# A change to a kernel

A Trainium2 kernel in raw Bass. Each change is traced through the code before it is run; then its result is given, and at the end why.

## The inputs

From the reference program:

~~~python
kernel_name = 'mk_conv_preact_d2_conv_nchw256_r2_c597e8'
~~~

The reference program's inputs, by name, type and shape:

~~~text
x: float32 [4, 128, 112, 112]
L0_conv_ln_gamma: float32 [128]
L0_conv_ln_beta: float32 [128]
L0_conv_w_qkv: float32 [384, 128]
L0_conv_b_qkv: float32 [384]
L0_conv_w_out: float32 [128, 128]
L0_conv_b_out: float32 [128]
L1_conv_Wqkv: float32 [128, 384]
L1_conv_bqkv: float32 [384]
L1_conv_dw_w: float32 [128, 1, 3, 3]
L1_conv_dw_b: float32 [128]
L1_conv_Wproj: float32 [128, 128]
L1_conv_bproj: float32 [128]
L1_conv_bn1_g: float32 [128]
L1_conv_bn1_b: float32 [128]
L1_conv_bn1_m: float32 [128]
L1_conv_bn1_v: float32 [128]
L1_conv_alpha1: float32 [1]
L1_conv_Wfc1: float32 [128, 1024]
L1_conv_bfc1: float32 [1024]
L1_conv_Wfc2: float32 [1024, 128]
L1_conv_bfc2: float32 [128]
L1_conv_bn2_g: float32 [128]
L1_conv_bn2_b: float32 [128]
L1_conv_bn2_m: float32 [128]
L1_conv_bn2_v: float32 [128]
L1_conv_alpha2: float32 [1]
~~~

## The kernel

This version passes the check below. Parts that the changes do not touch are left out, as marked.

~~~python
from contextlib import ExitStack
import numpy as np
import concourse.bass as bass
from concourse import mybir
F32 = mybir.dt.float32
BF16 = mybir.dt.bfloat16
ALU = mybir.AluOpType
ACT = mybir.ActivationFunctionType
AX = mybir.AxisListType
P = 128
NIMG, C, H, W = 4, 128, 112, 112
HW = H * W
WIN, NH, HD = 8, 8, 16
STRIP_ROWS = WIN
STRIPS = H // STRIP_ROWS
STRIP = STRIP_ROWS * W
GROUP_PAIRS = (4, 3)
GROUP_FIRST = (0, 4)
GROUPS = 2 * STRIPS
QUADS = 4
VCOLS = 2 * (HD + 1)
BLOCK_ROWS = 4
BLOCK = BLOCK_ROWS * W
BLOCKS = H // BLOCK_ROWS
CM = 1024
NF = CM // P
QW = W + 2
KV_TILES = STRIP // P
KV_CHUNKS = ((0, 2), (2, 2), (4, 2), (6, 1))
# ... lines 30 to 47 stand in the diff
        cm = sb("cm", [P, len(CMATS), P])
        w1 = sb("w1", [P, CM])
        w2 = sb("w2", [P, NF, P])
# ... lines 51 to 57 stand in the diff
        mv = sb("mv", [P, 2])
        gmv = sb("gmv", [P, 2])
        gdev = sb("gdev", [P, 2])
# ... lines 61 to 67 stand in the diff
        def wmat(name):
            return wm[:, WMATS.index(name), :]
        def cmat(name):
            return cm[:, CMATS.index(name), :]
        PAR = ["bq_s", "bk_lo", "bk_hi", "s1", "B1", "cb", "s2", "B2", "r1", "r2"]
        def par_(name):
            k = PAR.index(name)
            return par[:, k:k + 1]
        stack_b = ExitStack()
        xg = sb("xg", [P, 2, 512], F32, stack_b)
        lnst = sb("lnst", [P, 2, 4, 6], F32, stack_b)
        lnmv = sb("lnmv", [P, 2, 4, 2], F32, stack_b)
        lnve = sb("lnve", [P, 2, 4], F32, stack_b)
# ... lines 81 to 92 stand in the diff
        ob = sb("ob", [P, 2, 512], F32, stack_b)
        stack_b.close()
# ... lines 95 to 98 left out
        krel = sb("krel", [P, 2, 2, P], F32, stack_c)
        tb = sb("tb", [P, BLOCK], F32, stack_c)
# ... lines 101 to 106 stand in the diff
        bank = [ctx.enter_context(nc.psum_tensor(f"bank{n}", [P, 512], F32)) for n in range(8)]
        consts_loaded = sem("consts_loaded")
        x_loaded = sem("x_loaded")
        ones_set = sem("ones_set")
        waits_passed = sem("waits_passed")
        consts_cast = sem("consts_cast")
# ... lines 113 to 130 left out
        lnrs_ready = sem("lnrs_ready")
        xc_ready = sem("xc_ready")
        xnt_mm = sem("xnt_mm")
        xn_ready = sem("xn_ready")
        q_mm = sem("q_mm")
        q_ready = sem("q_ready")
        k_mm = sem("k_mm")
        k_ready = sem("k_ready")
        v_mm = sem("v_mm")
        v_ready = sem("v_ready")
        qk16_ready = sem("qk16_ready")
        smax_mm = sem("smax_mm")
        max_ready = sem("max_ready")
        mt_mm = sem("mt_mm")
        mt_ready = sem("mt_ready")
        st_mm = sem("st_mm")
        prob_ready = sem("prob_ready")
        pv_mm = sem("pv_mm")
        rden_ready = sem("rden_ready")
        oh_ready = sem("oh_ready")
        ot_mm = sem("ot_mm")
        ot_ready = sem("ot_ready")
        out_mm = sem("out_mm")
        ob_ready = sem("ob_ready")
        x1_ready = sem("x1_ready")
# ... lines 156 to 158 left out
        lq_ready = sem("lq_ready")
# ... lines 160 to 177 left out
        NCONST = 8
        def windows(s, gg):
            w0, n = 2 * GROUP_FIRST[gg], 2 * GROUP_PAIRS[gg]
            a = ximg[:, bass.ds(s * STRIP, STRIP)]
            return a.rearrange("p (r w c) -> p w r c", r=WIN, w=W // WIN)[:, w0:w0 + n]
# ... lines 183 to 200 stand in the diff
                    step(i * BLOCKS + s * 2 + bb, s, s * 2 + bb, bb,
                         isinstance(s, int) and s == STRIPS - 1 and bb == 1)
            strip(0)
            with eng.Fori(1, STRIPS - 1) as s:
                strip(s)
            strip(STRIPS - 1)
        def hold(eng):
            eng.sem_inc(waits_passed, 1)
        block = ctx.enter_context(nc.Block())
# ... lines 210 to 217 stand in the diff
            def store(i, b, bb, B):
                sp.wait_ge(y_ready, B + 1)
                sp.dma_start(out_d[bass.ds(i, 1), :, bass.ds(b * BLOCK, BLOCK)].rearrange("a p n -> p (a n)"),
                             yb[:, bb, :]).then_inc(y_stored[bb], 16)
            with sp.Fori(0, NIMG - 1) as i:
                def strip(s, last):
                    for bb in range(2):
                        store(i, s * 2 + bb, bb, i * BLOCKS + s * 2 + bb)
                    if last:
                        for bb in range(2):
                            sp.wait_ge(y_stored[bb], (i + 1) * (16 * STRIPS))
                    sp.dma_start(ximg[:, bass.ds(s * STRIP, STRIP)],
                                 x_d[bass.ds(i + 1, 1), :, bass.ds(s * STRIP, STRIP)]
                                 .rearrange("a p n -> p (a n)")).then_inc(x_loaded, 16)
                with sp.Fori(0, STRIPS - 1) as s:
                    strip(s, False)
                strip(STRIPS - 1, True)
            with sp.Fori(0, STRIPS) as s:
                for bb in range(2):
                    store(NIMG - 1, s * 2 + bb, bb, (NIMG - 1) * BLOCKS + s * 2 + bb)
            for bb in range(2):
                sp.wait_ge(y_stored[bb], 16 * NIMG * STRIPS)
        @block.gpsimd
        def _(pool):
            g = nc.gpsimd
# ... lines 243 to 249 stand in the diff
            def gn_coef(n):
                pool.wait_ge(gvar_ready, n + 1)
                hold(pool)
                g.tensor_tensor(gcoef[:, 0:1], gdev[:, 1:2], neghalf[:, 0:1], ALU.pow).then_inc(grs_ready, 1)
                pool.wait_ge(grs_ready, n + 1)
                hold(pool)
                g.tensor_scalar(gcoef[:, 1:2], gmv[:, 0:1], -1.0, gcoef[:, 0:1], ALU.mult, ALU.mult)\
                    .then_inc(gcoef_ready, 1)
            def ln_rstd(G, gg):
                n = GROUP_PAIRS[gg]
                pool.wait_ge(lnmv_ready, G + 1)
                hold(pool)
                g.tensor_scalar_add(lnve[:, gg, 0:n], lnmv[:, gg, 0:n, 1], LN_EPS).then_inc(lnve_ready, 1)
# ... lines 263 to 295 stand in the diff
                g.memset(qv[:, 0:1, :], 0.0)
                g.memset(qv[:, H + 1:H + 2, :], 0.0)
# ... lines 298 to 301 left out
        def _(act):
            a = nc.scalar
            act.wait_ge(par_ready, 1)
            def xn_evac(G, gg):
                n = P * GROUP_PAIRS[gg]
                act.wait_ge(xnt_mm, G + 1)
                a.activation(xn[:, gg, 0:n], bank[5][:, 0:n], ACT.Identity, bias=v("beta"),
                             scale=v("gamma")).then_inc(xn_ready, 1)
# ... lines 310 to 354 stand in the diff
                group_loop(act, i, step, prologue, epilogue)
                act.wait_ge(pad_ready, i + 1)
                def krel_evac(K, cc, n):
                    act.wait_ge(kv_ready, K + 1)
                    a.activation(krel[:, cc % 2, 0:n, :], kv[:, cc % 2, 0:n, 0, :], ACT.Relu)\
                        .then_inc(krel_ready, 1)
                def strip_c(s, first):
                    for bb in range(2):
                        B = i * BLOCKS + s * 2 + bb
                        act.wait_ge(lq_mm, B + 1)
# ... lines 365 to 371 stand in the diff
                            act.wait_ge(ctx_mm, K - 1)
                        krel_evac(K, cc, n)
                strip_c(0, True)
                with act.Fori(1, STRIPS) as s:
                    strip_c(s, False)
                act.wait_ge(mtap_mm, i + 1)
                for t in range(3):
                    m = a.activation(mtap[:, 3 * t:3 * t + 3, :],
                                     bank[t][:, 0:3 * P].rearrange("p (t o) -> p t o", o=P), ACT.Copy)
                m.then_inc(mtap_ready, 1)
                def step_d(B, s, b, bb, last):
                    for j in range(NF):
                        act.wait_ge(h_mm, B * NF + j + 1)
                        a.activation(hb[:, j, :], bank[j % 4][:, 0:BLOCK], ACT.Gelu,
                                     bias=fc1b[:, j:j + 1]).then_inc(h_ready, 1)
                block_loop(act, i, step_d)
# ... lines 388 to 396 stand in the diff
            d.tensor_tensor(par_("bk_lo"), v("bk"), v("mask_lo"), ALU.mult)
# ... lines 398 to 404 stand in the diff
                    d.memset(vx[64 * s:64 * s + 64, b, :, :, c:c + 1], 1.0)
            dve.wait_ge(par_chain, 2)
            d.tensor_tensor(par_("r1"), par_("r1"), v("g1"), ALU.mult)
            d.tensor_tensor(par_("r2"), par_("r2"), v("g2"), ALU.mult).then_inc(par_chain, 1)
            dve.wait_ge(par_chain, 3)
            d.tensor_tensor(par_("B1"), v("m1"), par_("r1"), ALU.mult)
            d.tensor_tensor(par_("B2"), v("m2"), par_("r2"), ALU.mult)
            d.tensor_tensor(par_("s1"), par_("r1"), v("a1"), ALU.add)
            d.tensor_tensor(par_("s2"), par_("r2"), v("a2"), ALU.add).then_inc(par_chain, 1)
            dve.wait_ge(par_chain, 4)
            d.tensor_tensor(par_("B1"), v("b1"), par_("B1"), ALU.subtract)
            d.tensor_tensor(par_("B2"), v("b2"), par_("B2"), ALU.subtract)
            dve.wait_ge(cb_mm, 1)
            d.tensor_tensor(par_("cb"), bank[7][:, 0:1], v("bproj"), ALU.add).then_inc(par_ready, 1)
            dve.wait_ge(par_ready, 1)
            def group_norm(n):
                dve.wait_ge(gst_ready, n + 1)
                hold(dve)
# ... lines 423 to 428 left out
                d.tensor_tensor(gdev[:, 0:1], gdev[:, 0:1], gdev[:, 0:1], ALU.mult).then_inc(gdev_ready, 1)
                dve.wait_ge(gvar_mm, n + 1)
                d.scalar_tensor_tensor(gdev[:, 1:2], bank[7][:, 2:3], GN_EPS, gmv[:, 1:2], ALU.add,
                                       ALU.add).then_inc(gvar_ready, 1)
            def gn_apply(G, s, gg):
                d.tensor_scalar(by_window(xg[:, gg, :], gg), windows(s, gg), gcoef[:, 0:1],
                                gcoef[:, 1:2], ALU.mult, ALU.add).then_inc(xg_ready, 1)
            def ln_stats(G, gg):
# ... lines 437 to 443 stand in the diff
                for t in range(n):
                    m = d.bn_aggr(lnmv[:, gg, t, :], lnst[:, gg, t, :])
                m.then_inc(lnmv_ready, 1)
            def ln_norm(G, gg):
# ... lines 448 to 503 stand in the diff
                for h in range(2):
# ... lines 505 to 527 stand in the diff
                hold(dve)
                with dve.Fori(0, GROUPS) as h:
                    d.bn_stats(gstats[:, bass.ds(h, 1), :].rearrange("p a c -> p (a c)"),
# ... lines 531 to 534 left out
                hold(dve)
                group_loop(dve, i, step, prologue, epilogue)
                group_norm(i * 2 + 1)
                dve.wait_ge(gcoef_ready, i * 2 + 2)
                hold(dve)
                def norm_strip(s, sp):
                    d.tensor_scalar(tst[:, sp, :], ximg[:, bass.ds(s * STRIP, STRIP)], gcoef[:, 0:1],
                                    gcoef[:, 1:2], ALU.mult, ALU.add).then_inc(tst_ready, 1)
                def strip_c(s, first):
                    for cc, (_, n) in enumerate(KV_CHUNKS):
                        K = (i * STRIPS + s) * len(KV_CHUNKS) + cc
                        dve.wait_ge(kv_mm, K + 1)
                        if not (first and cc < 2):
                            dve.wait_ge(ctx_mm, K - 1)
                        src = bank[2 + cc % 2][:, 0:2 * P * n].rearrange("p (t c) -> p t c", c=2 * P)
                        bias = cm[:, CMATS.index("bias_lk"):CMATS.index("bias_lk") + 2, :]\
                            .rearrange("p (a b) c -> p a (b c)", a=1).to_broadcast([P, n, 2 * P])
                        d.tensor_tensor(kv[:, cc % 2, 0:n].rearrange("p t b c -> p t (b c)"), src, bias,
                                        ALU.add).then_inc(kv_ready, 1)
# ... lines 554 to 565 left out
                dve.wait_ge(ctx_mm, (i + 1) * (STRIPS * len(KV_CHUNKS)))
                d.tensor_tensor(ctxt[:], bank[6][:, 0:P], cmat("cmask"), ALU.mult).then_inc(ctxt_ready, 1)
                def mix(B, b, bb):
                    d.tensor_scalar(tb[:], ximg[:, bass.ds(b * BLOCK, BLOCK)], gcoef[:, 0:1],
                                    gcoef[:, 1:2], ALU.mult, ALU.add).then_inc(tb_ready, 1)
                    dve.wait_ge(tb_ready, B + 1)
                    dve.wait_ge(conv_mm, B + 1)
                    d.scalar_tensor_tensor(zb[:], bank[4 + bb][:, 0:BLOCK], par_("cb"), tb[:], ALU.add,
                                           ALU.add).then_inc(zb_ready, 1)
                    dve.wait_ge(zb_ready, B + 1)
                    d.tensor_scalar(t1[:, bb, :], zb[:], par_("s1"), par_("B1"), ALU.mult, ALU.add)\
                        .then_inc(t1_ready, 1)
                def step_d(B, s, b, bb, last):
                    if not last:
                        mix(B + 1, b + 1, 1 - bb)
                    dve.wait_ge(ff_mm, B + 1)
                    d.scalar_tensor_tensor(z2[:], bank[6 + bb][:, 0:BLOCK], v("bfc2"), t1[:, bb, :],
                                           ALU.add, ALU.add).then_inc(z2_ready, 1)
                    dve.wait_ge(z2_ready, B + 1)
                    d.tensor_scalar(z3[:], z2[:], par_("s2"), par_("B2"), ALU.mult, ALU.add)\
                        .then_inc(t2_ready, 1)
                    if not (isinstance(b, int) and b < 2):
                        dve.wait_ge(y_stored[bb], (i * STRIPS + s) * 16)
                    dve.wait_ge(t2_ready, B + 1)
                    d.tensor_tensor(yb[:, bb, :], z3[:], ximg[:, bass.ds(b * BLOCK, BLOCK)],
                                    ALU.add).then_inc(y_ready, 1)
                mix(i * BLOCKS, 0, 0)
                block_loop(dve, i, step_d)
        @block.tensor
# ... lines 595 to 601 stand in the diff
                pe.wait_ge(gmv_ready, n + 1)
                mm(bank[7][:, 0:2], cmat("gmat"), mv[:], start=True, stop=True).then_inc(gmean_mm, 1)
                pe.wait_ge(gdev_ready, n + 1)
                mm(bank[7][:, 2:3], cmat("gmat"), gdev[:, 0:1], start=True, stop=True).then_inc(gvar_mm, 1)
# ... lines 606 to 714 stand in the diff
                group_loop(pe, i, step, prologue, epilogue)
                group_norm(i * 2 + 1)
                pe.wait_ge(ob_ready, (i + 1) * GROUPS)
                def lq(s, sp, bb):
                    B = i * BLOCKS + s * 2 + bb
                    mm(bank[4 + bb][:, 0:BLOCK], wmat("lwq"), tst[:, sp, bb * BLOCK:(bb + 1) * BLOCK],
                       start=True, stop=True).then_inc(lq_mm, 1)
                def lkv(sp, cc):
                    t0, n = KV_CHUNKS[cc]
                    for t in range(n):
                        m = mm(bank[2 + cc % 2][:, 2 * P * t:2 * P * t + 2 * P],
                               tst[:, sp, P * (t0 + t):P * (t0 + t) + P],
# ... lines 727 to 729 left out
                def context(K, cc, first=False, last=False):
# ... lines 731 to 736 left out
                def strip_c(s, sp, first):
                    K0 = (i * STRIPS + s) * len(KV_CHUNKS)
                    pe.wait_ge(tst_ready, i * STRIPS + s + 1)
                    for bb in range(2):
                        if not first:
                            pe.wait_ge(lq_ready, i * BLOCKS + s * 2 + bb - 1)
# ... lines 743 to 764 left out
                pe.wait_ge(lq_ready, (i + 1) * BLOCKS)
                pe.wait_ge(mtap_ready, i + 1)
                def conv(B, b, bb):
                    for t, (dy, dx) in enumerate(TAPS):
                        src = qimg[:, bass.ds(b * (BLOCK_ROWS * QW) + dy * QW, BLOCK_ROWS * QW)]\
# ... lines 770 to 772 left out
                def fc1(B, bb, j):
                    pe.wait_ge(h_ready, B * NF + j - 3) if j >= 4 else None
                    mm(bank[j % 4][:, 0:BLOCK], w1[:, P * j:P * j + P], t1[:, bb, :], start=True,
                       stop=True).then_inc(h_mm, 1)
                def fc2(B, bb, j):
                    pe.wait_ge(h_ready, B * NF + j + 1)
                    m = mm(bank[6 + bb][:, 0:BLOCK], w2[:, j, :], hb[:, j, :], start=(j == 0),
# ... lines 780 to 783 left out
                def step_d(B, s, b, bb, last):
# ... lines 785 to 789 left out
                    if not last:
                        conv(B + 1, b + 1, 1 - bb)
                    for j in range(NF - LAG, NF):
# ... lines 793 to 799 stand in the diff
    grp = np.arange(P) // (C // 32)
# ... lines 801 to 810 stand in the diff
    import concourse.bacc as _bacc
    from concourse.bass_utils import run_bass_kernel_spmd as _run
    a = {k: np.asarray(t) for k, t in inputs.items()}
    eye, gmat, cmask, sel, mask_lo, mask_hi = _constants()
    o = _HEAD_ORDER
    wqkv, bqkv = a["L0_conv_w_qkv"], a["L0_conv_b_qkv"]
    lw, lb = a["L1_conv_Wqkv"], a["L1_conv_bqkv"]
    col = {
        "gamma": a["L0_conv_ln_gamma"], "beta": a["L0_conv_ln_beta"], "bq": bqkv[0:C][o],
        "bk": bqkv[C:2 * C][o], "bout": a["L0_conv_b_out"], "dwb": a["L1_conv_dw_b"],
        "bproj": a["L1_conv_bproj"], "g1": a["L1_conv_bn1_g"], "b1": a["L1_conv_bn1_b"],
        "m1": a["L1_conv_bn1_m"], "v1": a["L1_conv_bn1_v"], "a1": np.broadcast_to(a["L1_conv_alpha1"], (C,)),
# ... lines 823 to 838 stand in the diff
        "x_in": a["x"].reshape(NIMG, C, HW),
        "vec_in": vec,
        "fc1b_in": a["L1_conv_bfc1"].reshape(NF, P).T,
        "dw_in": a["L1_conv_dw_w"].reshape(C, 9),
        "wm_in": np.stack([wmats[n] for n in WMATS], axis=1),
# ... lines 844 to 849 stand in the diff
    args = [nc.dram_tensor(k, t.shape, mybir.dt.from_np(t.dtype), kind="ExternalInput").ap()
            for k, t in arrays.items()]
    args.append(nc.dram_tensor("y_out", (NIMG, C, HW), F32, kind="ExternalOutput").ap())
    build(nc, *args)
    r = _run(nc, [arrays], core_ids=[0])
    return r.results[0]["y_out"].reshape(NIMG, C, H, W)
~~~

## The check

Each version is built for the chip and then run in the instruction-level simulator with its race detector on. The run must end, and the outputs must be finite and agree with the reference within bounds. A version can fail by a data race, a semaphore race, a deadlock, NaN or inf, wrong values, a read of memory that it has not written, or a refusal by the build. The simulator fills memory that was never written with NaN and refuses most reads of bytes that still belong to an earlier tile.

## Change 1, to the kernel above

~~~diff
--- before.py
+++ after.py
@@ -30,18 +30,18 @@
 TAPS = [(dy, dx) for dy in range(3) for dx in range(3)]
 GN_EPS, LN_EPS, BN_EPS = 1e-5, 1e-5, 1e-5
 VEC = ["gamma", "beta", "bq", "bk", "bout", "dwb", "bproj", "g1", "b1", "m1", "v1", "a1", "bfc2",
-       "g2", "b2", "m2", "v2", "a2", "mask_lo", "mask_hi"]
+       "g2", "b2", "m2", "v2", "a2", "mask_lo", "mask_hi", "bv", "blq"]
 NVEC = len(VEC)
 WMATS = ["wq", "wk", "wv", "wout", "lwq", "lwk", "lwv", "wproj"]
-CMATS = ["ident", "gmat", "cmask", "sel", "bias_v", "bias_lk", "bias_lv"]
-def build(nc, x_d, vec_d, fc1b_d, dw_d, wm_d, cm_d, w1_d, w2_d, out_d):
+CMATS = ["ident", "gmat", "cmask", "bias_lk", "bias_lv"]
+def build(nc, x_d, vec_d, fc1b_d, dw_d, wm_d, cm_d, w1_d, w2_d, sel_d, out_d):
     with ExitStack() as ctx:
         def sb(name, shape, dt=F32, stack=ctx):
             return stack.enter_context(nc.sbuf_tensor(name, shape, dt))
         def sem(name):
             return ctx.enter_context(nc.semaphore(name))
         ximg = sb("ximg", [P, HW])
-        vec = sb("vec", [P, NVEC + 1])
+        vec = sb("vec", [P, NVEC])
         fc1b = sb("fc1b", [P, NF])
         dw = sb("dw", [P, 9])
         wm = sb("wm", [P, len(WMATS), P])
@@ -51,7 +51,7 @@
         wp9 = sb("wp9", [P, 9, P])
         mtap = sb("mtap", [P, 9, P])
         ident16 = sb("ident16", [P, P], BF16)
-        sel16 = sb("sel16", [P, P], BF16)
+        sel16 = sb("sel16", [32, 16, P], BF16)
         neghalf = sb("neghalf", [P, 4])
         par = sb("par", [P, 16])
         gstats = sb("gstats", [P, GROUPS, 6])
@@ -61,7 +61,8 @@
         gcoef = sb("gcoef", [P, 4])
         ctxt = sb("ctxt", [P, P])
         vx = sb("vx", [P, 2, 8, QUADS, VCOLS])
-        mx = sb("mx", [P, 2, 4, QUADS, 32], BF16)
+        qbd = sb("qbd", [P, 2, 8, QUADS, 64])
+        mx = sb("mx", [P, 2, 32], BF16)
         def v(name, n=1):
             k = VEC.index(name)
             return vec[:, k:k + n]
@@ -81,12 +82,11 @@
         lnrs = sb("lnrs", [P, 2, 4], F32, stack_b)
         xc = sb("xc", [P, 2, 512], F32, stack_b)
         xn = sb("xn", [P, 2, 512], F32, stack_b)
-        qh = sb("qh", [P, 2, 512], F32, stack_b)
         kx = sb("kx", [P, 2, 8, 2, 64], F32, stack_b)
-        q16 = sb("q16", [P, 2, 512], BF16, stack_b)
+        q16 = sb("q16", [P, 2, 8, QUADS, 64], BF16, stack_b)
         k16 = sb("k16", [P, 2, 8, 2, 64], BF16, stack_b)
-        mt16 = sb("mt16", [P, 2, 512], BF16, stack_b)
-        prob = sb("prob", [P, QUADS, 512], F32, stack_b)
+        mt16 = sb("mt16", [32, 2, P], BF16, stack_b)
+        prob = sb("prob", [P, 8, QUADS, 64], F32, stack_b)
         rden = sb("rden", [P, 2, 4, 8], F32, stack_b)
         oh = sb("oh", [P, 2, 512], F32, stack_b)
         ot = sb("ot", [P, 2, 512], F32, stack_b)
@@ -101,6 +101,7 @@
         zb = sb("zb", [P, BLOCK], F32, stack_c)
         t1 = sb("t1", [P, 2, BLOCK], F32, stack_c)
         hb = sb("hb", [P, NF, BLOCK], F32, stack_c)
+        sel_f = hb[0:32, :, :].rearrange("p a b -> p (a b)")[:, 0:16 * P]
         z2 = sb("z2", [P, BLOCK], F32, stack_c)
         z3 = sb("z3", [P, BLOCK], F32, stack_c)
         yb = sb("yb", [P, 2, BLOCK], F32, stack_c)
@@ -183,18 +184,18 @@
         def by_window(t, gg):
             n = 2 * GROUP_PAIRS[gg]
             return t[:, 0:64 * n].rearrange("p (w r c) -> p w r c", r=WIN, c=WIN)
-        def group_loop(eng, i, step, prologue=None, epilogue=None):
-            if prologue:
-                prologue(i * GROUPS)
-            for gg in range(2):
-                step(i * GROUPS + gg, 0, gg, gg == 0, False)
+        def group_loop(eng, i, step, prologue, epilogue):
+            prologue(i * GROUPS)
+            def strip(s, g0):
+                for gg in range(2):
+                    def near(k, g=g0 + gg if g0 is not None else None):
+                        return g is None or 0 <= g + k < GROUPS
+                    step(i * GROUPS + s * 2 + gg, s, gg, near)
+            strip(0, 0)
             with eng.Fori(1, STRIPS - 1) as s:
-                for gg in range(2):
-                    step(i * GROUPS + s * 2 + gg, s, gg, False, False)
-            for gg in range(2):
-                step(i * GROUPS + 2 * (STRIPS - 1) + gg, STRIPS - 1, gg, False, gg == 1)
-            if epilogue:
-                epilogue(i * GROUPS)
+                strip(s, None)
+            strip(STRIPS - 1, GROUPS - 2)
+            epilogue(i * GROUPS)
         def block_loop(eng, i, step):
             def strip(s):
                 for bb in range(2):
@@ -210,8 +211,8 @@
         @block.sync
         def _(sp):
             for dst, src in ((vec, vec_d), (fc1b, fc1b_d), (dw, dw_d), (wm, wm_d), (cm, cm_d),
-                             (w1, w1_d), (w2, w2_d)):
-                sp.dma_start(dst[:], src).then_inc(consts_loaded, 16)
+                             (w1, w1_d), (w2, w2_d), (sel_f, sel_d)):
+                sp.dma_start(dst[:] if dst is not sel_f else sel_f, src).then_inc(consts_loaded, 16)
             for s in range(STRIPS):
                 sp.dma_start(ximg[:, s * STRIP:(s + 1) * STRIP],
                              x_d[0, :, s * STRIP:(s + 1) * STRIP]).then_inc(x_loaded, 16)
@@ -243,7 +244,8 @@
             g.memset(neghalf[:], -0.5).then_inc(ones_set, 1)
             g.memset(vx[:], 0.0).then_inc(ones_set, 1)
             g.memset(mx[:], 0.0).then_inc(ones_set, 1)
-            pool.wait_ge(ones_set, 3)
+            g.memset(qbd[:], 0.0).then_inc(ones_set, 1)
+            pool.wait_ge(ones_set, 4)
             pool.wait_ge(par_sq, 2)
             g.tensor_tensor(par_("r1"), par_("s1"), neghalf[:, 0:1], ALU.pow).then_inc(par_chain, 1)
             g.tensor_tensor(par_("r2"), par_("s2"), neghalf[:, 0:1], ALU.pow).then_inc(par_chain, 1)
@@ -263,33 +265,25 @@
                 pool.wait_ge(lnve_ready, G + 1)
                 g.tensor_tensor(lnrs[:, gg, 0:n], lnve[:, gg, 0:n], neghalf[:, 0:n], ALU.pow)\
                     .then_inc(lnrs_ready, 1)
-            def cast_qk(G, gg):
-                n = GROUP_PAIRS[gg]
-                pool.wait_ge(q_ready, G + 1)
-                hold(pool)
-                g.tensor_copy(q16[:, gg, 0:P * n], qh[:, gg, 0:P * n])
-                pool.wait_ge(k_ready, G + 1)
-                hold(pool)
-                g.tensor_copy(k16[:, gg, 0:2 * n], kx[:, gg, 0:2 * n]).then_inc(qk16_ready, 1)
             def prologue(G):
                 ln_rstd(G, 0)
-                cast_qk(G, 0)
+                ln_rstd(G + 1, 1)
             def residual(G, s, gg):
                 pool.wait_ge(ob_ready, G + 1)
                 hold(pool)
                 xw = windows(s, gg)
                 g.tensor_tensor(xw, xw, by_window(ob[:, gg, :], gg), ALU.add).then_inc(x1_ready, 1)
-            def step(G, s, gg, first, last):
-                if not last:
-                    ln_rstd(G + 1, 1 - gg)
-                if not first:
-                    residual(G - 1, *((s - 1, 1) if gg == 0 else (s, 0)))
-                if not last:
-                    cast_qk(G + 1, 1 - gg)
+            def step(G, s, gg, near):
+                if near(-2):
+                    residual(G - 2, s - 1, gg)
+                if near(2):
+                    ln_rstd(G + 2, gg)
+            def epilogue(G0):
+                for gg in range(2):
+                    residual(G0 + GROUPS - 2 + gg, STRIPS - 1, gg)
             with pool.Fori(0, NIMG) as i:
                 gn_coef(i * 2)
-                group_loop(pool, i, step, prologue,
-                           lambda G0: residual(G0 + GROUPS - 1, STRIPS - 1, 1))
+                group_loop(pool, i, step, prologue, epilogue)
                 pool.wait_ge(x1_ready, (i + 1) * GROUPS)
                 hold(pool)
                 qv = qimg[:].rearrange("p (r c) -> p r c", c=QW)
@@ -310,45 +304,52 @@
             def qk_evac(G, gg):
                 n = P * GROUP_PAIRS[gg]
                 act.wait_ge(q_mm, G + 1)
-                a.activation(qh[:, gg, 0:n], bank[5][:, 0:n], ACT.Identity, bias=par_("bq_s"),
-                             scale=float(HD) ** -0.5).then_inc(q_ready, 1)
+                for j in range(QUADS):
+                    r = slice(32 * j, 32 * j + 32)
+                    m = a.activation(qbd[r, gg, 0:n // 64, j, :],
+                                     bank[4][r, 0:n].rearrange("p (w q) -> p w q", q=64), ACT.Identity,
+                                     bias=par_("bq_s")[r], scale=float(HD) ** -0.5)
+                m.then_inc(q_ready, 1)
                 act.wait_ge(k_mm, G + 1)
-                kp = bank[4][:, 0:n].rearrange("p (w k) -> p w k", k=64)
+                kp = bank[5][:, 0:n].rearrange("p (w k) -> p w k", k=64)
                 a.activation(kx[:, gg, 0:n // 64, 0, :], kp, ACT.Identity, bias=par_("bk_lo"),
                              scale=v("mask_lo"))
                 a.activation(kx[:, gg, 0:n // 64, 1, :], kp, ACT.Identity, bias=par_("bk_hi"),
                              scale=v("mask_hi")).then_inc(k_ready, 1)
-            def exps(G, gg, first):
-                n = P * GROUP_PAIRS[gg]
-                if not first:
-                    act.wait_ge(pv_mm, G)
-                act.wait_ge(st_mm, G + 1)
-                for j in range(QUADS):
-                    e = a.activation(prob[:, j, 0:n], bank[j][:, 0:n], ACT.Exp)
-                e.then_inc(prob_ready, 1)
+            def exps(G, gg):
+                for b in range(GROUP_PAIRS[gg]):
+                    if b % 2 == 0:
+                        act.wait_ge(st_mm, G * 2 + 1 + b // 2)
+                    m = a.activation(prob[:, 2 * b:2 * b + 2].rearrange("p w j q -> p (w j q)"), bank[b][:],
+                                     ACT.Exp)
+                m.then_inc(prob_ready, 1)
             def ot_evac(G, gg):
                 n = P * GROUP_PAIRS[gg]
                 act.wait_ge(ot_mm, G + 1)
-                a.activation(ot[:, gg, 0:n], bank[5][:, 0:n], ACT.Copy).then_inc(ot_ready, 1)
+                a.activation(ot[:, gg, 0:n], bank[4][:, 0:n], ACT.Identity, bias=v("bv")).then_inc(ot_ready, 1)
             def ob_evac(G, gg):
                 n = P * GROUP_PAIRS[gg]
                 act.wait_ge(out_mm, G + 1)
-                a.activation(ob[:, gg, 0:n], bank[4][:, 0:n], ACT.Identity, bias=v("bout"))\
+                a.activation(ob[:, gg, 0:n], bank[5][:, 0:n], ACT.Identity, bias=v("bout"))\
                     .then_inc(ob_ready, 1)
             def prologue(G):
                 xn_evac(G, 0)
                 qk_evac(G, 0)
-            def step(G, s, gg, first, last):
-                if not first:
+                xn_evac(G + 1, 1)
+            def step(G, s, gg, near):
+                if near(-2):
+                    act.wait_ge(lnrs_ready, G + 1)
+                    ob_evac(G - 2, gg)
+                if near(1):
+                    qk_evac(G + 1, 1 - gg)
+                exps(G, gg)
+                if near(2):
+                    xn_evac(G + 2, gg)
+                if near(-1):
                     ot_evac(G - 1, 1 - gg)
-                if not last:
-                    xn_evac(G + 1, 1 - gg)
-                exps(G, gg, first)
-                if not first:
-                    ob_evac(G - 1, 1 - gg)
-                if not last:
-                    qk_evac(G + 1, 1 - gg)
             def epilogue(G0):
+                act.wait_ge(x1_ready, G0 + GROUPS - 2)
+                ob_evac(G0 + GROUPS - 2, 0)
                 ot_evac(G0 + GROUPS - 1, 1)
                 ob_evac(G0 + GROUPS - 1, 1)
             with act.Fori(0, NIMG) as i:
@@ -365,7 +366,7 @@
                         rows = qimg[:, bass.ds((s * 2 + bb) * (BLOCK_ROWS * QW) + QW, BLOCK_ROWS * QW)]
                         a.activation(rows.rearrange("p (r c) -> p r c", c=QW)[:, :, 1:W + 1],
                                      bank[4 + bb][:, 0:BLOCK].rearrange("p (r c) -> p r c", c=W),
-                                     ACT.Relu, bias=vec[:, NVEC:NVEC + 1]).then_inc(lq_ready, 1)
+                                     ACT.Relu, bias=v("blq")).then_inc(lq_ready, 1)
                     for cc, (_, n) in enumerate(KV_CHUNKS):
                         K = (i * STRIPS + s) * len(KV_CHUNKS) + cc
                         if not (first and cc < 2):
@@ -388,9 +389,9 @@
         @block.vector
         def _(dve):
             d = nc.vector
-            dve.wait_ge(consts_loaded, 16 * 7)
+            dve.wait_ge(consts_loaded, 16 * NCONST)
             d.tensor_copy(ident16[:], cmat("ident"))
-            d.tensor_copy(sel16[:], cmat("sel")).then_inc(consts_cast, 1)
+            d.tensor_copy(sel16[:].rearrange("p a b -> p (a b)"), sel_f).then_inc(consts_cast, 1)
             for t in range(9):
                 d.tensor_scalar(wp9[:, t, :], wmat("wproj"), dw[:, t:t + 1], None, ALU.mult)
             d.tensor_scalar(par_("bq_s"), v("bq"), float(HD) ** -0.5, None, ALU.mult)
@@ -398,7 +399,7 @@
             d.tensor_tensor(par_("bk_hi"), v("bk"), v("mask_hi"), ALU.mult)
             d.tensor_scalar(par_("s1"), v("v1"), BN_EPS, None, ALU.add).then_inc(par_sq, 1)
             d.tensor_scalar(par_("s2"), v("v2"), BN_EPS, None, ALU.add).then_inc(par_sq, 1)
-            dve.wait_ge(ones_set, 3)
+            dve.wait_ge(ones_set, 4)
             for s in range(2):
                 c = (HD + 1) * s + HD
                 for b in range(2):
@@ -437,7 +438,7 @@
                 n = GROUP_PAIRS[gg]
                 dve.wait_ge(xt_mm, G + 1)
                 for t in range(n):
-                    m = d.bn_stats(lnst[:, gg, t, :], bank[4][:, P * t:P * t + P])
+                    m = d.bn_stats(lnst[:, gg, t, :], bank[5][:, P * t:P * t + P])
                 m.then_inc(lnst_ready, 1)
                 dve.wait_ge(lnst_ready, G + 1)
                 hold(dve)
@@ -448,56 +449,51 @@
                 n = GROUP_PAIRS[gg]
                 dve.wait_ge(lnrs_ready, G + 1)
                 for t in range(n):
-                    m = d.tensor_scalar(xc[:, gg, P * t:P * t + P], bank[4][:, P * t:P * t + P],
+                    m = d.tensor_scalar(xc[:, gg, P * t:P * t + P], bank[5][:, P * t:P * t + P],
                                         lnmv[:, gg, t, 0:1], lnrs[:, gg, t:t + 1], ALU.subtract, ALU.mult)
                 m.then_inc(xc_ready, 1)
             def v_evac(G, gg):
                 n = GROUP_PAIRS[gg]
                 dve.wait_ge(v_mm, G + 1)
                 for w2 in range(2):
-                    rows = slice(64 * w2, 64 * w2 + 64)
                     for s in range(2):
-                        src = bank[5][rows, 0:P * n].rearrange("p (t j s d) -> p t j s d", j=QUADS, s=2,
-                                                               d=HD)[:, :, :, s, :]
-                        bias = cmat("bias_v")[rows].rearrange("p (t j s d) -> p t j s d", t=1, j=QUADS, s=2,
-                                                              d=HD)[:, :, :, s, :]
+                        src = bank[4][64 * w2:64 * w2 + 64, 0:P * n]\
+                            .rearrange("p (t j s d) -> p t j s d", j=QUADS, s=2, d=HD)[:, :, :, s, :]
                         dst = vx[64 * s:64 * s + 64, gg, w2:2 * n:2, :, (HD + 1) * s:(HD + 1) * s + HD]
-                        m = d.tensor_tensor(dst, src, bias.to_broadcast([64, n, QUADS, HD]), ALU.add)
+                        m = d.tensor_copy(dst, src)
                 m.then_inc(v_ready, 1)
+            def cast_qk(G, gg):
+                n = GROUP_PAIRS[gg]
+                dve.wait_ge(q_ready, G + 1)
+                d.tensor_copy(q16[:, gg, 0:2 * n], qbd[:, gg, 0:2 * n])
+                dve.wait_ge(k_ready, G + 1)
+                d.tensor_copy(k16[:, gg, 0:2 * n], kx[:, gg, 0:2 * n]).then_inc(qk16_ready, 1)
             def maxima(G, gg):
-                n = GROUP_PAIRS[gg]
                 dve.wait_ge(smax_mm, G + 1)
-                for j in range(QUADS):
-                    m = d.tensor_reduce(mx[:, gg, 0:n, j, 0:2],
-                                        bank[j][:, 0:P * n].rearrange("p (t s k) -> p t s k", s=2, k=64),
-                                        AX.X, ALU.max)
+                for b in range(GROUP_PAIRS[gg]):
+                    m = d.tensor_reduce(mx[:, gg, 8 * b:8 * b + 8],
+                                        bank[b][:].rearrange("p (e k) -> p e k", k=64), AX.X, ALU.max)
                 m.then_inc(max_ready, 1)
             def mt_evac(G, gg):
-                n = P * GROUP_PAIRS[gg]
                 dve.wait_ge(mt_mm, G + 1)
-                d.tensor_copy(mt16[:, gg, 0:n], bank[4][:, 0:n // 2].bitcast(BF16)).then_inc(mt_ready, 1)
-            def normalise(G, gg):
-                n = GROUP_PAIRS[gg]
-                dve.wait_ge(pv_mm, G + 1)
-                def part(h):
-                    k = min(2, n - 2 * h)
-                    return k, bank[6 + h][:, 0:k * QUADS * VCOLS].rearrange("p (t e c) -> p t e c", e=8, c=HD + 1)
-                for h in range(2):
-                    k, src = part(h)
-                    m = d.reciprocal(rden[:, gg, 2 * h:2 * h + k, :], src[:, :, :, HD])
-                m.then_inc(rden_ready, 1)
-                dve.wait_ge(rden_ready, G + 1)
-                for h in range(2):
-                    k, src = part(h)
-                    r = rden[:, gg, 2 * h:2 * h + k, :].unsqueeze(3).to_broadcast([P, k, 8, HD])
-                    dst = oh[:, gg, 2 * P * h:2 * P * h + P * k].rearrange("p (t e c) -> p t e c", e=8, c=HD)
-                    m = d.tensor_tensor(dst, src[:, :, :, 0:HD], r, ALU.mult)
-                m.then_inc(oh_ready, 1)
+                d.tensor_copy(mt16[:, gg, :], bank[4][0:32, 0:64].bitcast(BF16)).then_inc(mt_ready, 1)
+            def normalise(G, gg, h):
+                k = min(2, GROUP_PAIRS[gg] - 2 * h)
+                dve.wait_ge(pv_mm, G * 2 + 1 + h)
+                src = bank[6 + h][:, 0:k * QUADS * VCOLS].rearrange("p (t e c) -> p t e c", e=8, c=HD + 1)
+                d.reciprocal(rden[:, gg, 2 * h:2 * h + k, :], src[:, :, :, HD]).then_inc(rden_ready, 1)
+                dve.wait_ge(rden_ready, G * 2 + 1 + h)
+                r = rden[:, gg, 2 * h:2 * h + k, :].unsqueeze(3).to_broadcast([P, k, 8, HD])
+                dst = oh[:, gg, 2 * P * h:2 * P * h + P * k].rearrange("p (t e c) -> p t e c", e=8, c=HD)
+                d.tensor_tensor(dst, src[:, :, :, 0:HD], r, ALU.mult).then_inc(oh_ready, 1)
             def prologue(G):
                 gn_apply(G, 0, 0)
                 gn_apply(G + 1, 0, 1)
                 ln_stats(G, 0)
                 ln_norm(G, 0)
+                ln_stats(G + 1, 1)
+                cast_qk(G, 0)
+                ln_norm(G + 1, 1)
                 v_evac(G, 0)
             def strip_stats(s, G):
                 dve.wait_ge(x1_ready, G)
@@ -505,23 +501,28 @@
                     src = ximg[:, bass.ds(s * STRIP + h * BLOCK, BLOCK)]
                     m = d.bn_stats(gstats[:, bass.ds(s * 2 + h, 1), :].rearrange("p a c -> p (a c)"), src)
                 return m
-            def step(G, s, gg, first, last):
-                if not last:
-                    ln_stats(G + 1, 1 - gg)
+            def step(G, s, gg, near):
+                if near(2):
+                    gn_apply(G + 2, s + 1, gg)
                 maxima(G, gg)
-                if not last:
-                    ln_norm(G + 1, 1 - gg)
-                if not first:
-                    normalise(G - 1, 1 - gg)
+                if near(-1):
+                    normalise(G - 1, 1 - gg, 0)
                 mt_evac(G, gg)
-                if not last:
+                if near(-1):
+                    normalise(G - 1, 1 - gg, 1)
+                if near(2):
+                    ln_stats(G + 2, gg)
+                if near(1):
+                    cast_qk(G + 1, 1 - gg)
+                if near(2):
+                    ln_norm(G + 2, gg)
+                if near(1):
                     v_evac(G + 1, 1 - gg)
-                if gg == 1 and not (isinstance(s, int) and s == 0):
+                if gg == 1 and near(-2):
                     strip_stats(s - 1, G - 1)
-                if not (isinstance(s, int) and s == STRIPS - 1):
-                    gn_apply(G + 2, s + 1, gg)
             def epilogue(G0):
-                normalise(G0 + GROUPS - 1, 1)
+                normalise(G0 + GROUPS - 1, 1, 0)
+                normalise(G0 + GROUPS - 1, 1, 1)
                 strip_stats(STRIPS - 1, G0 + GROUPS).then_inc(gst_ready, 1)
             with dve.Fori(0, NIMG) as i:
                 dve.wait_ge(x_loaded, (i + 1) * (16 * STRIPS))
@@ -595,7 +596,7 @@
         def _(pe):
             mm = nc.tensor.matmul
             tr = nc.tensor.transpose
-            pe.wait_ge(consts_loaded, 16 * 7)
+            pe.wait_ge(consts_loaded, 16 * NCONST)
             pe.wait_ge(consts_cast, 1)
             mm(bank[7][:, 0:1], wmat("wproj"), v("dwb"), start=True, stop=True).then_inc(cb_mm, 1)
             def group_norm(n):
@@ -606,109 +607,124 @@
             def ln_transpose(G, gg):
                 pe.wait_ge(xg_ready, G + 1)
                 for t in range(GROUP_PAIRS[gg]):
-                    m = tr(bank[4][:, P * t:P * t + P], xg[:, gg, P * t:P * t + P], cmat("ident"))
+                    m = tr(bank[5][:, P * t:P * t + P], xg[:, gg, P * t:P * t + P], cmat("ident"))
                 m.then_inc(xt_mm, 1)
             def ln_back(G, gg):
                 pe.wait_ge(xc_ready, G + 1)
                 for t in range(GROUP_PAIRS[gg]):
                     m = tr(bank[5][:, P * t:P * t + P], xc[:, gg, P * t:P * t + P], cmat("ident"))
                 m.then_inc(xnt_mm, 1)
-            def project(G, gg):
+            def project_q(G, gg):
                 n = P * GROUP_PAIRS[gg]
                 pe.wait_ge(xn_ready, G + 1)
-                mm(bank[5][:, 0:n], wmat("wq"), xn[:, gg, 0:n], start=True, stop=True).then_inc(q_mm, 1)
-                mm(bank[4][:, 0:n], wmat("wk"), xn[:, gg, 0:n], start=True, stop=True).then_inc(k_mm, 1)
-                pe.wait_ge(q_ready, G + 1)
+                mm(bank[4][:, 0:n], wmat("wq"), xn[:, gg, 0:n], start=True, stop=True).then_inc(q_mm, 1)
+            def project_k(G, gg):
+                n = P * GROUP_PAIRS[gg]
+                mm(bank[5][:, 0:n], wmat("wk"), xn[:, gg, 0:n], start=True, stop=True).then_inc(k_mm, 1)
+            def project_v(G, gg):
                 for t in range(GROUP_PAIRS[gg]):
-                    m = mm(bank[5][:, P * t:P * t + P], xn[:, gg, P * t:P * t + P], wmat("wv"),
+                    m = mm(bank[4][:, P * t:P * t + P], xn[:, gg, P * t:P * t + P], wmat("wv"),
                            start=True, stop=True)
                 m.then_inc(v_mm, 1)
             def score_rows(G, gg):
                 pe.wait_ge(qk16_ready, G + 1)
                 for w in range(2 * GROUP_PAIRS[gg]):
-                    t, w2 = w // 2, w % 2
-                    for j in range(QUADS):
-                        r = slice(32 * j, 32 * j + 32)
-                        m = mm(bank[j][64 * w2:64 * w2 + 64, P * t:P * t + P],
-                               q16[r, gg, 64 * w:64 * w + 64],
-                               k16[r, gg, w, :, :].rearrange("p s k -> p (s k)"), start=True, stop=True)
+                    for jj in range(2):
+                        c = 256 * (w % 2) + P * jj
+                        m = mm(bank[w // 2][:, c:c + P],
+                               q16[:, gg, w, 2 * jj:2 * jj + 2, :].rearrange("p j q -> p (j q)"),
+                               k16[:, gg, w, :, :].rearrange("p s k -> p (s k)"), start=True, stop=True)
                 m.then_inc(smax_mm, 1)
-            def score_cols(G, gg):
-                n = GROUP_PAIRS[gg]
+            def transpose_maxima(G, gg):
                 pe.wait_ge(max_ready, G + 1)
-                b4 = bank[4][:, 0:256].bitcast(BF16)
-                for t in range(n):
-                    m = tr(b4[:, P * t:P * t + P], mx[:, gg, t].rearrange("p j c -> p (j c)"), ident16[:])
-                m.then_inc(mt_mm, 1)
-            def score_cols2(G, gg):
-                n = GROUP_PAIRS[gg]
-                pe.wait_ge(mt_ready, G + 1)
-                for j in range(QUADS):
-                    r = slice(32 * j, 32 * j + 32)
-                    mm(bank[j][:, 0:P * n], sel16[r, :], mt16[r, gg, 0:P * n], start=True, stop=True,
-                       skip_group_check=True)
-                for w in range(2 * n):
-                    for j in range(QUADS):
-                        r = slice(32 * j, 32 * j + 32)
-                        m = mm(bank[j][:, 64 * w:64 * w + 64],
-                               kx[r, gg, w, :, :].rearrange("p s k -> p (s k)"),
-                               qh[r, gg, 64 * w:64 * w + 64], start=False, stop=True,
-                               skip_group_check=True)
+                tr(bank[4][0:32, 0:64].bitcast(BF16), mx[:, gg, :], ident16[:]).then_inc(mt_mm, 1)
+            def score_cols(G, gg, h):
+                for w in range(4 * h, min(4 * h + 4, 2 * GROUP_PAIRS[gg])):
+                    c = 256 * (w % 2)
+                    for jj in range(2):
+                        mm(bank[w // 2][:, c + P * jj:c + P * jj + P], sel16[:, 2 * w + jj, :], mt16[:, gg, :],
+                           start=(jj == 0), stop=True, skip_group_check=True)
+                    m = mm(bank[w // 2][:, c:c + 256], kx[:, gg, w, :, :].rearrange("p s k -> p (s k)"),
+                           qbd[:, gg, w, :, :].rearrange("p j q -> p (j q)"), start=False, stop=True,
+                           skip_group_check=True)
                 m.then_inc(st_mm, 1)
-            def attend(G, gg):
-                pe.wait_ge(prob_ready, G + 1)
-                for w in range(2 * GROUP_PAIRS[gg]):
+            def attend(G, gg, h):
+                for w in range(4 * h, min(4 * h + 4, 2 * GROUP_PAIRS[gg])):
                     t, w2 = w // 2, w % 2
                     for j in range(QUADS):
                         c = (t % 2) * QUADS * VCOLS + j * VCOLS
-                        m = mm(bank[6 + t // 2][64 * w2:64 * w2 + 64, c:c + VCOLS],
-                               prob[:, j, 64 * w:64 * w + 64], vx[:, gg, w, j, :], start=True, stop=True)
+                        m = mm(bank[6 + h][64 * w2:64 * w2 + 64, c:c + VCOLS], prob[:, w, j, :],
+                               vx[:, gg, w, j, :], start=True, stop=True)
                 m.then_inc(pv_mm, 1)
             def out_transpose(G, gg):
-                pe.wait_ge(oh_ready, G + 1)
+                pe.wait_ge(oh_ready, G * 2 + 2)
                 for t in range(GROUP_PAIRS[gg]):
-                    m = tr(bank[5][:, P * t:P * t + P], oh[:, gg, P * t:P * t + P], cmat("ident"))
+                    m = tr(bank[4][:, P * t:P * t + P], oh[:, gg, P * t:P * t + P], cmat("ident"))
                 m.then_inc(ot_mm, 1)
             def out_project(G, gg):
                 n = P * GROUP_PAIRS[gg]
                 pe.wait_ge(ot_ready, G + 1)
-                mm(bank[4][:, 0:n], wmat("wout"), ot[:, gg, 0:n], start=True, stop=True).then_inc(out_mm, 1)
+                mm(bank[5][:, 0:n], wmat("wout"), ot[:, gg, 0:n], start=True, stop=True).then_inc(out_mm, 1)
             def prologue(G):
                 ln_transpose(G, 0)
                 ln_back(G, 0)
-                project(G, 0)
-            def step(G, s, gg, first, last):
+                project_q(G, 0)
+                project_k(G, 0)
+                pe.wait_ge(k_ready, G + 1)
+                project_v(G, 0)
+                ln_transpose(G + 1, 1)
+                ln_back(G + 1, 1)
+            def step(G, s, gg, near):
                 ng = 1 - gg
-                if not first:
+                if near(-1):
                     pe.wait_ge(prob_ready, G)
                 score_rows(G, gg)
-                if not last:
-                    ln_transpose(G + 1, ng)
-                if not first:
+                if near(1):
+                    pe.wait_ge(xn_ready, G + 2)
+                if near(-2):
+                    out_project(G - 2, gg)
+                if near(1):
+                    if not near(-2):
+                        pe.wait_ge(v_ready, G + 1)
+                    project_q(G + 1, ng)
+                    if near(-2):
+                        pe.wait_ge(ob_ready, G - 1)
+                    project_k(G + 1, ng)
+                if near(-1):
+                    pe.wait_ge(prob_ready, G)
                     pe.wait_ge(v_ready, G)
-                    attend(G - 1, ng)
-                    pe.wait_ge(v_ready, G + 1)
+                    if near(-2):
+                        pe.wait_ge(oh_ready, G * 2 - 2)
+                    attend(G - 1, ng, 0)
+                if near(1):
+                    pe.wait_ge(q_ready, G + 2)
+                else:
+                    pe.wait_ge(ot_ready, G - 1)
+                transpose_maxima(G, gg)
+                if near(-1):
+                    attend(G - 1, ng, 1)
+                if near(2):
+                    pe.wait_ge(k_ready, G + 2)
+                    ln_transpose(G + 2, gg)
+                pe.wait_ge(mt_ready, G + 1)
+                score_cols(G, gg, 0)
+                if near(1):
+                    project_v(G + 1, ng)
+                score_cols(G, gg, 1)
+                if near(2):
+                    ln_back(G + 2, gg)
+                if near(-1):
+                    if near(1):
+                        pe.wait_ge(v_ready, G + 2)
                     out_transpose(G - 1, ng)
-                if not last:
-                    pe.wait_ge(xc_ready, G + 2)
-                score_cols(G, gg)
-                if not last:
-                    if not first:
-                        pe.wait_ge(ot_ready, G)
-                    else:
-                        pe.wait_ge(v_ready, G + 1)
-                    ln_back(G + 1, ng)
-                score_cols2(G, gg)
-                if not first:
-                    out_project(G - 1, ng)
-                if not last:
-                    if not first:
-                        pe.wait_ge(ob_ready, G)
-                    project(G + 1, ng)
             def epilogue(G0):
                 G = G0 + GROUPS - 1
-                attend(G, 1)
+                out_project(G - 1, 0)
+                pe.wait_ge(prob_ready, G + 1)
+                attend(G, 1, 0)
+                attend(G, 1, 1)
                 out_transpose(G, 1)
+                pe.wait_ge(ob_ready, G)
                 out_project(G, 1)
             with pe.Fori(0, NIMG) as i:
                 group_norm(i * 2)
@@ -793,7 +809,6 @@
                         fc2(B, bb, j)
                 conv(i * BLOCKS, 0, 0)
                 block_loop(pe, i, step_d)
-NVEC_LBQ = NVEC
 _HEAD_ORDER = np.concatenate([np.arange(HD) + HD * (j + 4 * s) for j in range(QUADS) for s in range(2)])
 def _constants():
     eye = np.eye(P, dtype=np.float32)
@@ -801,10 +816,9 @@
     gmat = (grp[:, None] == grp[None, :]).astype(np.float32) * np.float32(0.25)
     head = np.arange(P) // HD
     cmask = (head[:, None] == head[None, :]).astype(np.float32) * np.float32(HD ** -0.5)
-    sel = np.zeros((P, P), np.float32)
-    for j in range(QUADS):
-        for s in range(2):
-            sel[32 * j + s, 64 * s:64 * s + 64] = -1.0
+    sel = np.zeros((32, 16, P), np.float32)
+    for r in range(32):
+        sel[r, r // 2, 64 * (r % 2):64 * (r % 2) + 64] = -1.0
     mask_lo = ((np.arange(P) // HD) % 2 == 0).astype(np.float32)
     return eye, gmat, cmask, sel, mask_lo, np.float32(1) - mask_lo
 def kernel(**inputs):
@@ -823,16 +837,16 @@
         "bfc2": a["L1_conv_bfc2"], "g2": a["L1_conv_bn2_g"], "b2": a["L1_conv_bn2_b"],
         "m2": a["L1_conv_bn2_m"], "v2": a["L1_conv_bn2_v"],
         "a2": np.broadcast_to(a["L1_conv_alpha2"], (C,)), "mask_lo": mask_lo, "mask_hi": mask_hi,
+        "bv": bqkv[2 * C:][o], "blq": lb[0:C],
     }
-    vec = np.stack([col[n] for n in VEC] + [lb[0:C]], axis=1)
+    vec = np.stack([col[n] for n in VEC], axis=1)
     wmats = {
         "wq": wqkv[0:C][o].T, "wk": wqkv[C:2 * C][o].T, "wv": wqkv[2 * C:][o].T,
         "wout": a["L0_conv_w_out"][:, o].T, "lwq": lw[:, 0:C], "lwk": lw[:, C:2 * C],
         "lwv": lw[:, 2 * C:], "wproj": a["L1_conv_Wproj"],
     }
     cmats = {
-        "ident": eye, "gmat": gmat, "cmask": cmask, "sel": sel,
-        "bias_v": np.broadcast_to(bqkv[2 * C:][o], (P, C)),
+        "ident": eye, "gmat": gmat, "cmask": cmask,
         "bias_lk": np.broadcast_to(lb[C:2 * C], (P, C)), "bias_lv": np.broadcast_to(lb[2 * C:], (P, C)),
     }
     arrays = {
@@ -844,6 +858,7 @@
         "cm_in": np.stack([cmats[n] for n in CMATS], axis=1),
         "w1_in": a["L1_conv_Wfc1"],
         "w2_in": a["L1_conv_Wfc2"].reshape(NF, P, C).transpose(1, 0, 2),
+        "sel_in": sel.reshape(32, 16 * P),
     }
     arrays = {k: np.ascontiguousarray(t) for k, t in arrays.items()}
     nc = _bacc.Bacc("TRN2", target_bir_lowering=False, num_devices=1)
~~~

### Trace

1. The diff, hunk by hunk.
 - Names: `VEC` gains `bv`, `blq`; `CMATS` loses `sel`, `bias_v`; `build` gains `sel_d`.
 - Buffers: `sel16` is [32,16,P], `qbd` is new, `mx` is [P,2,32], `q16` is block-shaped, `mt16` has 32 rows, `prob` is [P,8,QUADS,64], `qh` goes. `sel_f` is a view of `hb`.
 - `group_loop` passes `near`.
 - SP issues eight constant loads.
 - Pool: a fourth `ones_set`, no casts, residual lags two groups.
 - ACT: q goes to `qbd` from bank 4, k from bank 5, `exps` per bank, `bv` added in `ot_evac`.
 - DVE: casts, per-bank maxima, `normalise` in halves.
 - PE: q/v/mt/ot in bank 4; xt/xnt/k/out in bank 5; reordered steps.
 - Host: new `sel`, `sel_in`, vectors.

2. Constants. `build(... w1_d, w2_d, sel_d, out_d)` matches the dict order, with `sel_in` last and the output appended. Eight DMAs give 128 and `NCONST = 8` waits for 128. The old wait of 7 matched the old seven loads. `sel_f` is [32, 2048] of `hb`'s 3584 columns, as is `sel_d`. DVE copies it before it raises `par_ready`, which ACT awaits before ever writing `hb`, and PE waits `consts_cast`. `bias_lk`, `bias_lv` remain adjacent.

3. Space per partition. The persistent buffers come to about 105,268 bytes, with `qbd` 16,384, `sel16` 4,096, `cm` 2,560. Stack b is 54,336. Stack c, with `qimg` 51,984, `tst` 7,168 and `kv` 4,096 assumed for the left-out lines, is 93,968. The larger sum is 199,236 against about 212,992. It fits by over 13 KB.

4. Score layout. `score_rows` puts window w in bank w//2 at column `256 * (w % 2) + P * jj`; rows are (j%2, q), columns (s, k). The other quads' rows of `qbd` are zero from the Pool memset. DVE waits `ones_set` 4 and ACT waits `par_ready`, so zeros precede ACT's writes. The reduce gives e = 4(w%2)+2jj+s, hence mx column 8b+e = 4w+2jj+s. After the transpose that is row r, and `sel[r, r // 2, 64 * (r % 2)...] = -1` selects r = 2(2w+jj)+s for `sel16[:, 2*w+jj, :]`. The match is exact. For gg=1 only columns 0..23 are written; 24..31 are memset zeros.

5. Is `start=(jj == 0)` sound when jj=1 has never had its own start? By the Trainium skill's PSUM page, a first matmul clears the bits of the whole 2 KiB bank on the quadrants it writes. M is 128, so all four. w=0: jj=0 clears and writes 0..127; jj=1 finds clear bits and overwrites 128..255; the 256-column product adds on both. w=1: jj=0 clears again, but window 0 is finished and its data stays; 256..511 follow likewise. Nothing accumulates after losing its bits. The old scores under jj=1 are overwritten, not added.

6. Values. Bank b columns are (w%2, j, q), as `prob[:, 2*b:2*b+2]` flattens. `attend` uses `prob[:, w, j, :]` with `vx[:, gg, w, j, :]`. Leaving the bias out of `vx` is compensated by `bias=v("bv")` after division by the sum, since the weights sum to one; the channels are in order `[o]` on both. The ones columns are intact. For n=3, half 1 covers w=4,5 and k=1, consistently.

7. Operand legality. `tr(bank[4][0:32, 0:64].bitcast(BF16), mx[:, gg, :], ident16)` makes [32,128] bf16 from [128,32], with even unit-step runs. The q evacuations start at partitions 0/32/64/96 on both sides with a [32,1] bias. `v_evac` shapes are [64,n,4,16] on both sides. DVE may read PSUM; Pool touches none. Legal.

8. Bank 4 on PE, middle step G=10. `out_project(8)` waits `ot_ready` 9, so ot(8) is evacuated; `project_q(11)` writes. `q_ready` 12, then `transpose_maxima(10)`. `mt_ready` 11, then `project_v(11)`. `v_ready` 12, then `out_transpose(9)`. Every pair is closed. G=0 and G=1 use `v_ready` G+1 instead. G=27 uses `ot_ready` 26, then `mt_ready` 28 before `out_transpose(26)`.

9. Bank 5 at G=10: `xn_ready` 12, out(8); `ob_ready` 9, k(11); `k_ready` 12, xt(12); `xc_ready` 13, xnt(12). At G=27 there is no `xn_ready` wait, but `qk16_ready` 28 follows DVE's `k_ready` 28. In the epilogue, does `out_project(26)` overwrite out(25) unread? It waits `ot_ready` 27, raised by `ot_evac(26)`, which follows `ob_evac(25)` on ACT. The skill's TensorE page calls ACT a strict FIFO, which states queue order; completion follows because the two are in-order activations on one datapath, an inference the old `kx` pair under a single `k_ready` also needs. The following `ob_ready` 27 covers out(27).

10. Banks 0-3, 6, 7. `score_rows(G)` waits `prob_ready` G. `score_cols` follows `max_ready`. `exps` reads banks 0 and 1 at `st_mm` 2G+1 while PE fills 2 and 3, then waits 2G+2. `attend(G-1,0)` waits `oh_ready` 2G-2, both halves of G-2. `normalise` half h waits `pv_mm` 2(G-1)+1+h. The final `attend(27)` comes after `oh_ready` 54 in `out_transpose(26)`.

11. The removed `pv_mm` wait before writing single-buffered `prob`: both attends of G-1 stand before `score_cols(G,0)` on PE, and the skill states that matmuls complete in program order, so `st_mm` 2G+1 covers them. Others by the same token: `vx[ng]` is rewritten after `v_mm` G+2, later than `attend(G-1,1)`; `qbd`/`kx[ng]` after `q_mm` G+2, later than `score_cols(G-1)`; `q16` after `smax_mm` G+1; `xn[gg]` after `xnt_mm` G+3, later than `project_v(G)`.

12. `ob[gg]`: `ob_evac(G-2)` must follow Pool's `residual(G-4)`. ACT waits `lnrs_ready` G+1; Pool issues residual(G-4) then `ln_rstd(G)` in its step G-2, with two semaphore round trips between. Are Pool's cores a gap? A Pool instruction completes only when all eight cores finish, and each core takes its instructions in order, so the later completion implies the earlier one. The epilogue waits `x1_ready` 26, covering 24 and 25.

13. Deadlock at step G. ACT's ob(G-2) needs PE's out_project, which needs only step G-1 results. Then k(G+1), `qk_evac`, attend 0, mt, attend 1, xt(G+2), where `gn_apply(G+2)` is first on DVE. DVE's maxima, normalise 0, mt_evac, normalise 1, ln_stats follow PE's order. Pool's ln_rstd(G+2) needs ob(G-2) and lnmv, both available. v(G+1) precedes v_evac; ot(G-1) is last on PE and ACT. Prologue: q, k, `k_ready`, v, xt(1), xc, xnt(1) agree with DVE and ACT. No cycle.

14. Statistics: at gg=1, `strip_stats(s-1, G-1)` waits for residuals through G-2, the last of strip s-1. At G=3 the wait is 2; at 27 it is 26; the epilogue waits 28. `near(2)` in the dynamic loop reaches at most 27. `gn_apply` reads strip s+1 while Pool writes s-1.

15. Weighing: no fault stands. The riskiest access is the jj=1 selector matmul without start, closed by the whole-bank clear of `start=(jj == 0)`; next is `ob` reuse, closed by `lnrs_ready` G+1. The forecast is that it passes; the residue of doubt is in the omitted lines and orders that rest on another instruction's completion.

Verdict before the run: it passes the check (chance of passing: 85 in 100).

### Result

The version passed the check.

## Why change 1 passed

A near version failed with a data race:

~~~text
RaceCondition: Single-core race (core 0)
WRITE(ob) without proper synchronization with prior op READ(ob) which is Pool instruction #95, but this WRITE is only synchronized with Pool instructions through #94.
Prior Instruction I-305 :  PL TensorTensor out=[dt.float32@ximg_set+10752:[[12544, 128], [8, 8], [112, 8], [1, 8]]] in=[dt.float32@ximg_set+10752:[[12544, 128], [8, 8], [112, 8], [1, 8]], dt.float32@ob_set:[[1024, 128], [1, 512]]] op=AluOpType.add  update:S[x1_ready]++1
[cut]
~~~

From that version to this one:

~~~diff
--- before.py
+++ after.py
@@ -339,4 +339,5 @@
             def step(G, s, gg, near):
                 if near(-2):
+                    act.wait_ge(lnrs_ready, G + 1)
                     ob_evac(G - 2, gg)
                 if near(1):
@@ -348,4 +349,5 @@
                     ot_evac(G - 1, 1 - gg)
             def epilogue(G0):
+                act.wait_ge(x1_ready, G0 + GROUPS - 2)
                 ob_evac(G0 + GROUPS - 2, 0)
                 ot_evac(G0 + GROUPS - 1, 1)
~~~

`ob` has two slots, indexed by `gg`. So `ob_evac(G)` must come after Pool's `residual(G - 2, ...)` has read the same slot.

Inside the loop, `act.wait_ge(lnrs_ready, G + 1)` before `ob_evac(G - 2, gg)` covers `residual(G - 4)`. Pool issues `ln_rstd(G)` right after that residual.

The chain ends at group 27, because `near(2)` is false in steps 26 and 27. Pool's step 26 is only `residual(24)`, with no later `lnrs_ready`. The epilogue's `ob_evac(G0 + GROUPS - 2, 0)` therefore needs `act.wait_ge(x1_ready, G0 + GROUPS - 2)`, a count of G0 + 26, which covers residuals 24 and 25.

The message fits this place. The Pool read is at `ximg_set+10752` = 12 * 896, so strip 12. It spans eight windows and `ob` offset 0, so `gg` is 0: this is `residual(24)`. #94 is then likely the `pow` of `ln_rstd(27)`. The message does not print the ACT write; `ob_evac(26)` is the likely one.

The near version lacks both waits. On the printed chain, `xn_evac(G + 1)` already carries `lnrs_ready` order into step G, so the epilogue wait is the one that this race needs. Removing only one wait was not run.

The deciding rule, from the message, is that a write must be synchronised with the prior read.

The trace in hindsight. The forecast was right. Step 12 decided it: it pairs `ob_evac(G-2)` with `residual(G-4)` and closes the epilogue with `x1_ready` 26, "covering 24 and 25", which recounts correctly. Step 15 names only `lnrs_ready` G+1 for `ob`, while the near failure sits at the epilogue wait that step 12 had covered. Step 3 rests on assumed shapes for `qimg`, `tst` and `kv`; its sums recount to 199,236 bytes. Step 9 infers ACT completion order. The pass settles both for the check, along with the absence of a cycle argued in step 13, but not the chip's behaviour.

To carry over. When a pipeline is deepened and a slot's reuse is ordered by a later stage's semaphore, find the last trips where that stage is no longer issued, and check that the epilogue's write has its own wait on the slot's reader.
